# A change to a kernel

A Trainium2 kernel in raw Bass. Each change is traced through the code before it is run; then its result is given, and at the end why.

## The inputs

The reference program's inputs, by name, type and shape:

~~~text
L0_attn_x: float32 [1, 4096, 512]
L0_attn_w_qkv: float32 [1536, 512]
L0_attn_w_out: float32 [512, 512]
L0_attn_w_c1: float32 [128, 512]
L0_attn_w_c2: float32 [1, 128]
L0_ffn_w_gate: int8 [512, 2048]
L0_ffn_w_up: int8 [512, 2048]
L0_ffn_w_down: int8 [2048, 512]
L0_ffn_s_gate: float32 [2048]
L0_ffn_s_up: float32 [2048]
L0_ffn_s_down: float32 [512]
~~~

## The kernel

This version passes the check below. Parts that the changes do not touch are left out, as marked.

~~~python
from contextlib import ExitStack
import concourse.bass as bass
from concourse import mybir
F32 = mybir.dt.float32
F16 = mybir.dt.float16
BF16 = mybir.dt.bfloat16
I32 = mybir.dt.int32
ALU = mybir.AluOpType
ACT = mybir.ActivationFunctionType
AX = mybir.AxisListType
P = 128
EMB = 512
HEADS = 16
HEAD_DIM = EMB // HEADS
HALF = HEAD_DIM // 2
WINDOW = 64
INTER = 2048
EPS = 1e-5
SCALE = float(HEAD_DIM) ** -0.5
KC = EMB // P
TILE = 512
NB = TILE // P
HG = 4
NG = HEADS // HG
STEPS = NB * NG
X1_SCALE = 2.0 ** 10
PROB_BITS = 14
MASKED = -(2.0 ** 120)
EXPONENT_BITS = 0x7F800000
assert STEPS == INTER // P and WINDOW * 2 == P
def done(kind, instruction, steps=1):
    instruction.then_inc(kind[0], steps)
def wait(kind, eng, tile, n):
    sem, per_tile = kind
    value = tile * per_tile + (n + 1)
    if isinstance(value, int) and value <= 0:
        return
    eng.wait_ge(sem, value)
def free_view(ap, dims, offset=0):
    return bass.AP(ap.tensor, ap.offset + offset, [list(ap.ap[0])] + [list(d) for d in dims])
def build(nc, x, xT, w_qkvT, w_outT, w_gate, w_up, w_down, s_gate, s_up, s_down, rope, mask_mid, mask_first, unit,
# ... lines 42 to 44 left out
    S = x.shape[0]
    NT = S // TILE
    ctx = ExitStack()
    with ctx:
        def sb(name, shape, dt):
            return ctx.enter_context(nc.sbuf_tensor(name, shape, dt))
        def sem(name):
            return ctx.enter_context(nc.semaphore(name))
# ... lines 53 to 56 left out
        wd = sb("wd", [P, STEPS, EMB], F16)
        mask_tile = sb("mask_tile", [P, P], BF16)
        mask_start = sb("mask_start", [P, P], BF16)
        unit_rows = sb("unit_rows", [P, P], BF16)
        sdown = sb("sdown", [P, EMB], F32)
        tanh_scale = sb("tanh_scale", [P, STEPS], F32)
        fuse_scale = sb("fuse_scale", [P, STEPS], F32)
# ... lines 64 to 86 left out
        inv_sum = sb("inv_sum", [P, 2, HG], F32)
        x1 = sb("x1", [P, NB, EMB], F32)
        x1T = sb("x1T", [P, 2, KC, TILE], F16)
        fuse = sb("fuse", [P, STEPS, 2, TILE], F16)
        ffn_tmp = sb("ffn_tmp", [P, 2, TILE], F32)
        y = sb("y", [P, 2, EMB], F32)
        row_max = sb("row_max", [P, 2, 3, 4], F32)
        neg_max = sb("neg_max", [P, 2, 2, 4], F32)
        stats = sb("stats", [P, 4, 6], F32)
        mean_var = sb("mean_var", [P, 4, 2], F32)
        rstd = sb("rstd", [P, 4], F32)
        x_rows = qkT[:, 0:2, :, :].rearrange("p s h c -> p (s h c)").bitcast(F32).rearrange("p (b n) -> p b n", b=NB)
        fuse32 = fuse[:, :, :, :].rearrange("p s a t -> p (s a t)").bitcast(F32)
        ROPE_AT, SPLIT_AT = 8, (4, 12)
        rope_t = [fuse32[:, (ROPE_AT + i) * EMB:(ROPE_AT + i + 1) * EMB] for i in range(4)]
        split_flat = [fuse[:, :, :, :].rearrange("p s a t -> p (s a t)")[:, at * 2 * TILE:at * 2 * TILE + 2 * HEADS * P]
                      for at in SPLIT_AT]
        qk_split = [flat.rearrange("p (z h r d) -> p z h r d", z=2, h=HEADS, r=4) for flat in split_flat]
        x1_split = qkT[:, 2:4, :, :].rearrange("p s h c -> p (s h c)").rearrange("p (b z n) -> p b z n", b=NB, z=2)
        o_rows = v_own[:, :, :, :, :].rearrange("p b h z d -> p (b h z d)").bitcast(F32)\
            .rearrange("p (b n) -> p b n", b=NB)
        def halves(rows):
            return rows.bitcast(F16).rearrange("p (z h c) -> p z h c", z=2, h=HG)
        xT_slots = [halves(xT_sb[:, i, :, :].rearrange("p k t -> p (k t)")) for i in range(NB)]
        y_slots = [halves(y[:, i, :]) for i in range(2)]
        wu_slots = [wu[:, i, 0:2 * HG * P].rearrange("p (z h c) -> p z h c", z=2, h=HG) for i in range(2)]
        x1_slots = [halves(x1[:, i, :]) for i in range(NB)]
        wg_slots = [wg[:, i, 0:2 * HG * P].rearrange("p (z h c) -> p z h c", z=2, h=HG) for i in range(KC)]
        first_probsT = wg_slots + x1_slots
        FIRST_TURNED = len(first_probsT)
        next_xT = fuse32[:, 0:KC * TILE]
        rope_other = [fuse32[:, i * EMB:(i + 1) * EMB] for i in range(4)]
        wd32 = wd[:, :, :].rearrange("p s n -> p (s n)").bitcast(F32)
        first_x_rows = wd32[:, 0:NB * EMB].rearrange("p (b n) -> p b n", b=NB)
        first_rope_other = [wd32[:, (NB + i) * EMB:(NB + i + 1) * EMB] for i in range(4)]
        bank = [ctx.enter_context(nc.psum_tensor(f"bank{i}", [P, 512], F32)) for i in range(8)]
        bank32 = [b[:, :] for b in bank]
        S_BANKS, O_BANK = (4, 6, 5), 7
        FIRST_S_BANKS = (4, 1, 0)
        V_BANKS = (4, 6, 5, 7)
        FIRST_QK_BANKS = ((2, 3), (0, 1), (5, 6), (2, 3))
        FIRST_V_BANKS = (7, 1, 0, 3)
        FIRST_PROJ_BANKS = (2, 3, 6, 5)
        DOWN_BANKS = (5, 7)
        def ev(name, per_tile):
            return sem(name), per_tile
        v_done = ev("v_done", NB)
        qk_done = ev("qk_done", NB)
        scores_done = ev("scores_done", STEPS)
        pv_done = ev("pv_done", STEPS)
        gate_done = ev("gate_done", STEPS)
        up_done = ev("up_done", STEPS)
        down_done = ev("down_done", NB)
        proj_done = ev("proj_done", NB)
        v_high = ev("v_high", NB)
        qk_high = ev("qk_high", 4 * NB)
        fuse_high = ev("fuse_high", STEPS)
        exp_done = ev("exp_done", STEPS)
        probs_high = ev("probs_high", STEPS)
        tanh_done = ev("tanh_done", STEPS)
        x1_high = ev("x1_high", NB)
        k_carried = ev("k_carried", 1)
        tables_scaled = ev("tables_scaled", 1)
        rope_read = ev("rope_read", NB)
        rope_done = ev("rope_done", NB)
        qk_low = ev("qk_low", NB)
        first_qk_low = sem("first_qk_low")
        max_done = ev("max_done", STEPS)
        bias_done = ev("bias_done", STEPS)
        gated = ev("gated", STEPS)
        fused = ev("fused", STEPS)
        fuse_low = ev("fuse_low", STEPS)
        sum_inverted = ev("sum_inverted", STEPS)
        probs_ready = ev("probs_ready", STEPS)
        probs_low = ev("probs_low", STEPS)
        v_low = ev("v_low", NB)
        o_kept = ev("o_kept", STEPS // 2)
        down_read = ev("down_read", NB)
        ln2_chain = ev("ln2_chain", 4 * NB)
        y_ready = ev("y_ready", NB)
        proj_read = ev("proj_read", NB)
        ln1_chain = ev("ln1_chain", 3 * NB)
        x1_ready = ev("x1_ready", NB)
        x1_low = ev("x1_low", NB)
        x1_moved = ev("x1_moved", NB)
        rstd2 = ev("rstd2", NB)
        rstd1 = ev("rstd1", NB)
        xmax_found = ev("xmax_found", 1)
        xmax_spread = ev("xmax_spread", 1)
        scale_chain = ev("scale_chain", 8)
        qkT_in = [ev(f"qkT_in{j}", 32) for j in range(NB)]
        probsT_in = [ev(f"probsT_in{i}", 16 * STEPS // 4) for i in range(4)]
        first_probsT_in = [sem(f"first_probsT_in{i}") for i in range(FIRST_TURNED)]
        first_qkT_in = [[sem(f"first_qkT_in{j}_{g}") for g in range(2)] for j in range(NB)]
        v_cross_in = [ev(f"v_cross_in{j}", 32) for j in range(NB)]
        x1T_in = [ev(f"x1T_in{i}", 32) for i in range(2)]
        xT_in = [ev(f"xT_in{j}", 16) for j in range(NB)]
        passed = sem("passed")
        tables_in = sem("tables_in")
        rows_in = sem("rows_in")
        first_rows_in = sem("first_rows_in")
        y_moved = [sem(f"y_moved{i}") for i in range(2)]
        wout_in, wffn_in, const_in, sdown_in = sem("wout_in"), sem("wffn_in"), sem("const_in"), sem("sdown_in")
        wq_even_in = [sem(f"wq_even_in{k}") for k in range(KC)]
        wq_odd_in, wv_in = sem("wq_odd_in"), sem("wv_in")
        setup = sem("setup")
        SETUP_MAXIMA = KC + 1 + NB + 2
        pool_setup = sem("pool_setup")
        v_setup = sem("v_setup")
        v_spread = sem("v_spread")
        V_SETUP_STEPS = 9
        next_xT_in = sem("next_xT_in")
        consts_ready = sem("consts_ready")
        sdown_scaled = sem("sdown_scaled")
        fuse_inverted = sem("fuse_inverted")
        raw_const = y[:, :, :].rearrange("p a n -> p (a n)")
        s_raw = ffn_tmp[:, 0, 0:2 * STEPS]
        def wait_qkT(eng, a, j):
            if isinstance(a, int) and a == 0:
                for half in range(2):
                    eng.wait_ge(first_qkT_in[j][half], 32)
            else:
                wait(qkT_in[j], eng, a - 1, 31)
        def wait_qk_low(eng, a, j):
            if isinstance(a, int) and a == 0 and j < 2:
                eng.wait_ge(first_qk_low, j + 1)
            else:
                wait(qk_low, eng, a, j)
        def wait_x1T(eng, f, half):
            wait(x1T_in[half], eng, f, 31)
        def wait_xT(eng, a, j):
            wait(xT_in[j], eng, a, 15)
        def qk_banks(j, ffn):
            even, odd = (2 * (j % 2), 2 * (j % 2) + 1) if ffn else FIRST_QK_BANKS[j]
            return bank32[even], bank32[odd]
        def v_bank(j, ffn):
            return bank32[(V_BANKS if ffn else FIRST_V_BANKS)[j]]
        def proj_bank(j, ffn):
            return bank32[j if ffn else FIRST_PROJ_BANKS[j]]
        def s_bank(s, ffn):
            return bank32[S_BANKS[s % 3] if ffn or s >= 3 else FIRST_S_BANKS[s]]
        def split_place(s, ffn):
            return xT_slots[s % 2] if ffn else (y_slots + wu_slots)[s % 4]
        def probsT_place(s, ffn):
            return (xT_slots[2:] + y_slots)[s % 4] if ffn else first_probsT[s % FIRST_TURNED]
        def wait_probsT(eng, a, s, ffn):
            if ffn:
                wait(probsT_in[s % 4], eng, a - 1, 16 * (s // 4 + 1) - 1)
            else:
                eng.wait_ge(first_probsT_in[s % FIRST_TURNED], 16 * (s // FIRST_TURNED + 1))
        def wait_v_cross(eng, a, j):
            wait(v_cross_in[j], eng, a, 31)
        def rope_place(j, ffn):
            if j % 2 == 0:
                return rope_t
            return rope_other if ffn else first_rope_other
        def rows_place(ffn):
            return x_rows if ffn else first_x_rows
        def low_operands(j, i, ffn):
            z, odd = i // 2, i % 2
            part = slice(odd * HALF, (odd + 1) * HALF)
            twice = slice(2, 4) if z == 0 else slice(1, 4, 2)
            exact = free_view(rope_place(j, ffn)[2 * odd], [[HALF, HEADS], [0, 2], [1, HALF]], z * EMB // 2)
            high = free_view(qk_split[j % 2][:, z, 0, 0, part], [[P, HEADS], [0, 2], [1, HALF]])
            return qk_split[j % 2][:, z, :, twice, part], exact, high
        def probs_place(s, ffn):
            if ffn or s % 4 < 2:
                return probs[:, s % 2, :, :]
            return ffn_tmp[:, s % 2, :].rearrange("p (h c) -> p h c", h=HG)
        def bodies(eng, first, body):
            first()
            with eng.Fori(1, NT - 1) as t:
                body(t, True, True, True)
            body(NT - 1, True, True, False)
            body(NT, False, True, False)
        block = ctx.enter_context(nc.Block())
        @block.sync
        def _(sp):
            def load_xT(a, j, ffn=True):
                wait(*((pv_done, sp, a - 1, STEPS - 1) if ffn else (v_done, sp, a - 1, j)))
                src = xT.rearrange("(k p) s -> p k s", p=P)[:, :, bass.ds(a * TILE + j * P, P)]
                sp.dma_start(xT_sb[:, j, :, :], src).then_inc(xT_in[j][0], 16)
            def load_tables(a):
                wait(rope_read, sp, a - 1, NB - 1)
                src = rope[bass.ds(a * TILE, TILE), :].rearrange("(b p) c -> p b c", p=P)
                sp.dma_start(tables[:, :, :, :].rearrange("p b c i -> p b (c i)"), src).then_inc(tables_in, 16)
            def turn_qk(a, j):
                if j == 2 and not (isinstance(a, int) and a == 0):
                    for half in range(2):
                        wait_x1T(sp, a - 1, half)
                        sp.sem_inc(passed, 1)
                if j < 2:
# ... lines 279 to 282 left out
                for z, slot in ((0, j), (1, 2 * NB - 1 - j)):
                    sp.dma_start_transpose(qkT[:, slot, :, :], split_flat[j % 2][:, z * HEADS * P:(z + 1) * HEADS * P])\
                        .then_inc(qkT_in[j][0], 16)
            def first_turn_qk(j, half):
                if half == 0:
                    wait_qk_low(sp, 0, j)
                    sp.sem_inc(passed, 1)
                heads = slice(half * HEADS // 2, (half + 1) * HEADS // 2)
                for z, slot in ((0, j), (1, 2 * NB - 1 - j)):
                    at = (z * HEADS + heads.start) * P
                    sp.dma_start_transpose(qkT[:, slot, heads, :], split_flat[j % 2][:, at:at + HEADS * P // 2])\
                        .then_inc(first_qkT_in[j][half], 16)
            def cross_v(a, j):
                wait(v_low, sp, a, j)
                for part, b in ((slice(0, WINDOW), j), (slice(WINDOW, P), j + 1)):
                    sp.dma_start(v_cross[part, b, :, :, :].rearrange("p h z d -> p (h z d)"),
                                 v_own[part, j, :, :, :].rearrange("p h z d -> p (h z d)")).then_inc(v_cross_in[j][0], 16)
            def load_rows(a, j):
                if j == 0:
                    wait(scores_done, sp, a, 2 * NG - 1)
                sp.dma_start(x_rows[:, j, :], x[bass.ds(a * TILE + j * P, P), :]).then_inc(rows_in, 16)
            def turn_probs(a, s, ffn):
                wait(pv_done, sp, a, s - (4 if ffn else FIRST_TURNED))
                sp.sem_inc(passed, 1)
                if ffn and s in (2, 3):
                    sp.wait_ge(y_moved[s - 2], ((a - 1) * (NB // 2) + 1) * 16)
                    sp.sem_inc(passed, 1)
                wait(probs_low, sp, a, s)
                sp.sem_inc(passed, 1)
                sp.dma_start_transpose(probsT_place(s, ffn).rearrange("p z h c -> p (z h) c"),
                                       split_place(s, ffn).rearrange("p z h c -> p (z h c)"))\
                    .then_inc(probsT_in[s % 4][0] if ffn else first_probsT_in[s % FIRST_TURNED], 16)
            def turn_x1(f, j):
                wait(x1_low, sp, f, j)
                sp.sem_inc(passed, 1)
                sp.dma_start_transpose(x1T[:, :, :, j * P:(j + 1) * P].rearrange("p z k t -> p (z k) t"),
                                       x1_split[:, j, :, :].rearrange("p z n -> p (z n)")).then_inc(x1T_in[j // 2][0], 16)
            w_src = w_qkvT.rearrange("(k p) n -> p k n", p=P)
            load_xT(0, 0)
            for k in range(KC):
                sp.dma_start(wqkv[:, k, 0:EMB], w_src[:, k, 0:EMB]).then_inc(wq_even_in[k], 16)
            load_xT(0, 1)
            sp.dma_start(wqkv[:, :, EMB:2 * EMB], w_src[:, :, EMB:2 * EMB]).then_inc(wq_odd_in, 16)
            for src, dst in ((s_gate, s_raw[:, 0:STEPS]), (s_up, s_raw[:, STEPS:2 * STEPS])):
                sp.dma_start(dst, src).then_inc(const_in, 16)
            for j in range(2, NB):
                load_xT(0, j)
            load_tables(0)
            sp.dma_start(wqkv[:, :, 2 * EMB:], w_src[:, :, 2 * EMB:]).then_inc(wv_in, 16)
            sp.dma_start(next_xT.rearrange("p (k s) -> p k s", k=KC),
                         xT.rearrange("(k p) s -> p k s", p=P)[:, :, TILE:2 * TILE]).then_inc(next_xT_in, 16)
            sp.dma_start(sdown[:, :], s_down.to_broadcast([P, EMB])).then_inc(sdown_in, 16)
            sp.dma_start(wout[:, :, :], w_outT.rearrange("(k p) n -> p k n", p=P)).then_inc(wout_in, 16)
            sp.dma_start(first_x_rows, x[0:TILE, :].rearrange("(b p) n -> p b n", p=P)).then_inc(first_rows_in, 16)
            def first():
# ... lines 338 to 341 left out
                for s in range(STEPS):
# ... lines 343 to 352 left out
                    if s == 10:
                        load_tables(a + 1)
            def body(t, attn, ffn, more):
                a, f = t, t - 1
                if attn:
# ... lines 358 to 378 left out
        def _(pool):
# ... lines 380 to 386 left out
            def split_probs(a, s, ffn):
                wait(probs_high, pool, a, s)
                place = split_place(s, ffn)
                done(probs_low, pool.tensor_tensor(place[:, 1, :, :], probs_place(s, ffn), place[:, 0, :, :],
                                                   ALU.subtract))
            def split_fuse(f, s):
                wait(fuse_high, pool, f, s)
                done(fuse_low, pool.tensor_tensor(fuse[:, s, 1, :], ffn_tmp[:, s % 2, :], fuse[:, s, 0, :],
                                                  ALU.subtract))
            def spread_maximum(a):
                wait(xmax_found, pool, a - 1, 0)
                pool.sem_inc(passed, 1)
                done(xmax_spread, pool.partition_all_reduce(power[:, 0:1], largest[:, 0:1], P,
                                                            bass.bass_isa.ReduceOp.absmax))
            def keep_x1(a, j, ffn):
                wait(x1_ready, pool, a, j)
                pool.sem_inc(passed, 1)
                done(x1_moved, pool.tensor_copy(x1[:, j, :], rows_place(ffn)[:, j, :]))
            def split_low(a, j, ffn, parts=range(4)):
                for i in parts:
                    wait(qk_high, pool, a, 4 * j + i)
                    last = pool.tensor_tensor(*low_operands(j, i, ffn), ALU.subtract)
                if parts[-1] == 3:
                    done(qk_low, last, 1 if ffn or j > 2 else 3)
            def rope_sums(a, j, ffn):
                place = rope_place(j, ffn)
                wait(rope_read, pool, a, j)
                pool.tensor_tensor(place[0], place[0], place[1], ALU.subtract)
                done(rope_done, pool.tensor_tensor(place[2], place[2], place[3], ALU.add))
            def invert_deviation1(a, j):
                i = j % 2
                wait(ln1_chain, pool, a, 3 * j + 2)
                done(rstd1, pool.tensor_tensor(rstd[:, i:i + 1], mean_var[:, i, 1:2], half_power[:, :], ALU.pow))
            def first():
# ... lines 421 to 435 left out
                for src, dst in ((w_gate, wg), (w_up, wu)):
                    pool.dma_start(dst[:, :, :], src.rearrange("(k p) n -> p k n", p=P)).then_inc(wffn_in, 16)
                split_low(a + 1, 0, True)
                for j in range(2):
# ... lines 440 to 448 left out
                wait(qk_low, pool, a, NB - 1)
                pool.dma_start(wd[:, :, :], w_down.rearrange("(s p) n -> p s n", p=P)).then_inc(wffn_in, 16)
            def body(t, attn, ffn, more):
                a, f = t, t - 1
                if attn:
# ... lines 454 to 468 left out
                for j in range(NB):
                    i = 2 + j % 2
                    wait(ln2_chain, pool, f, 4 * j + 3)
                    done(rstd2, pool.tensor_tensor(rstd[:, i:i + 1], mean_var[:, i, 1:2], half_power[:, :], ALU.pow))
                    if attn:
# ... lines 474 to 478 left out
        def _(pe):
            def product(dst, pairs):
                for i, (lhsT, rhs) in enumerate(pairs):
                    last = pe.matmul(dst, lhsT, rhs, start=(i == 0), stop=(i == len(pairs) - 1))
                return last
            def qkv(j, part, dst, parts=range(KC)):
                cols = slice(part * EMB, (part + 1) * EMB)
                for k in parts:
                    last = pe.matmul(dst, xT_sb[:, j, k, :], wqkv[:, k, cols], start=(k == 0), stop=(k == KC - 1))
                return last
# ... lines 489 to 503 left out
            def project_odd(a, j, ffn, early=False, parts=range(KC)):
                if parts[0] == 0 and early:
                    wait(*((v_low, pe, a - 1, 2) if j == 0 else (proj_read, pe, a - 1, 1)))
                if j == 0 and not ffn:
                    pe.wait_ge(wq_odd_in, 16)
                last = qkv(j, 1, qk_banks(j, ffn)[1], parts)
                if parts[-1] == KC - 1:
                    done(qk_done, last)
# ... lines 512 to 528 left out
            def scores(a, s, ffn):
                b, g = s // NG, s % NG
                dst = s_bank(s, ffn)
                if not ffn:
# ... lines 533 to 541 left out
                    for quarter in range(4):
                        rows = slice(quarter * P // 4, (quarter + 1) * P // 4)
                        pe.matmul(dst[rows, :].rearrange("p (h c) -> p h c", h=HG), unit_rows[:, rows],
                                  free_view(mask[:, :], [[0, HG], [1, P]]), start=True, stop=False)
                    pe.wait_ge(first_qkT_in[b][g // 2], 32)
                elif g == 0:
                    wait_qkT(pe, a, b)
                if s == 0:
                    wait(k_carried, pe, a, 0)
                if ffn and s >= 3:
                    wait(probs_ready, pe, a, s - 3)
                elif ffn:
                    wait(v_low, pe, a, s)
                for h in range(HG):
                    head = HG * g + h
                    k_block = qkT[:, 2 * NB - 1 - b, head, :]
                    k_first = free_view(k_block, [[HEADS * P + WINDOW, 2], [1, WINDOW]])
                    for quarter, keys in enumerate((k_first, k_first, k_block, k_block)):
                        rows = slice(quarter * P // 4, (quarter + 1) * P // 4)
                        last = pe.matmul(dst[rows, h * P:(h + 1) * P], qkT[:, b, head, rows], keys,
                                         start=ffn, stop=ffn or h == HG - 1)
                done(scores_done, last)
            def weigh_v(a, s, ffn):
                b, g = s // NG, s % NG
                pair = s // 2
                wait_probsT(pe, a, s, ffn)
                if g == 0:
                    wait_v_cross(pe, a, b)
                if s == 0:
                    wait(v_low, pe, a, NB - 1 if ffn else 0)
                elif s % 2 == 0 and s:
                    wait(o_kept, pe, a, pair - 1)
                dst = bank32[O_BANK][:, (s % 2) * 2 * P:(s % 2 + 1) * 2 * P]
                for half, v in ((0, v_cross), (1, v_own)):
                    for z in range(2):
                        for h in range(HG):
                            weights = free_view(probsT_place(s, ffn)[:, 0, h, half * WINDOW:(half + 1) * WINDOW],
                                                [[HG * P, 2], [1, WINDOW]])
                            last = pe.matmul(dst[h * HEAD_DIM:(h + 1) * HEAD_DIM, half * P:(half + 1) * P],
                                             v[:, b, HG * g + h, z, :], weights, start=(z == 0), stop=(z == 1))
                done(pv_done, last)
            def inner(w, s, dst, rows=slice(0, TILE)):
                cols = slice(s * P, (s + 1) * P)
                return product(dst[:, rows], [(w[:, k, cols], x1T[:, z, k, rows]) for k in range(KC) for z in range(2)])
            def project_o(a, j, ffn):
                if j == 0 and not ffn:
                    pe.wait_ge(wout_in, 16)
                wait(o_kept, pe, a, 2 * j + 1)
                if ffn:
                    wait(fused if j % 2 else gated, pe, a - 1, STEPS - 2 + j // 2)
                else:
                    wait(*((rope_read, pe, a, NB - 1), (v_low, pe, a, NB - 1), (probs_ready, pe, a, STEPS - 3),
                           (probs_ready, pe, a, STEPS - 2))[j])
                done(proj_done, product(proj_bank(j, ffn), [(o_rows[:, j, k * P:(k + 1) * P], wout[:, k, :]) for k in range(KC)]))
            def down(f, j, attn):
                if j >= 2:
                    wait(down_read, pe, f, j - 2)
                elif attn:
                    wait(*((probs_ready, pe, f + 1, STEPS - 1) if j == 0 else (o_kept, pe, f + 1, STEPS // 2 - 1)))
                else:
                    wait(down_read, pe, f - 1, j + 2)
                rows = slice(j * P, (j + 1) * P)
                for s in range(STEPS):
                    if j == 0 and (s == 0 or s >= STEPS - 2):
                        wait(fuse_low, pe, f, STEPS - 3 if s == 0 else s)
                    for z in range(2):
                        last = pe.matmul(bank32[DOWN_BANKS[j % 2]], fuse[:, s, z, rows], wd[:, s, :],
                                         start=(s == 0 and z == 0), stop=(s == STEPS - 1 and z == 1))
                done(down_done, last)
            def warm_up():
                wait(k_carried, pe, 0, 0)
                zeros = qkT[:, 2 * NB, 0:HG, WINDOW:P]
                for _ in range(8):
                    pe.matmul(bank32[7][0:WINDOW, 0:HG * WINDOW].rearrange("p (h c) -> p h c", h=HG),
                              qkT[:, 2 * NB, 0, WINDOW:P], zeros, start=True, stop=True)
            def first():
                a, ffn = 0, False
                halves = (range(KC // 2), range(KC // 2, KC))
                warm_up()
                for j in range(2):
                    project_even(a, j, ffn)
                for j in range(2):
                    project_odd(a, j, ffn)
                project_even(a, 2, ffn)
                project_odd(a, 2, ffn)
                project_v(a, 0, ffn, halves[0])
                scores(a, 0, ffn)
                scores(a, 1, ffn)
                project_v(a, 0, ffn, halves[1])
                project_even(a, 3, ffn)
                for s in range(2, STEPS):
                    scores(a, s, ffn)
                    if s >= 8:
                        weigh_v(a, s - 8, ffn)
                    if s == 3:
                        project_odd(a, 3, ffn)
                    if 4 <= s < 10:
                        project_v(a, s // 2 - 1, ffn, halves[s % 2])
                    if s in (10, 11):
                        project_even(a + 1, 0, True, True, halves[s - 10])
                    if s == 12:
                        project_o(a, 0, ffn)
                    if s in (13, 14):
                        project_odd(a + 1, 0, True, True, halves[s - 13])
                    if s == 15:
                        project_even(a + 1, 1, True, True, halves[0])
                for s in range(8, STEPS):
# ... lines 649 to 660 left out
                project_o(a, NB - 1, ffn)
            def body(t, attn, ffn, more):
                a, f = t, t - 1
                if attn:
                    for j in range(2, NB):
                        project_even(a, j, ffn)
# ... lines 667 to 671 left out
                for s in range(STEPS):
                    gate_bank, up_bank = bank32[2 * (s % 2)], bank32[2 * (s % 2) + 1]
                    rows = slice(0, TILE)
                    if s == 0 and not attn:
                        wait(proj_read, pe, f, 1)
                        wait_x1T(pe, f, 0)
                        rows = slice(TILE // 2, TILE)
                        inner(wg, s, gate_bank, slice(0, TILE // 2))
                    if s == 0:
                        pe.wait_ge(wffn_in, 3 * 16)
                        for half in range(2):
                            wait_x1T(pe, f, half)
                    if s >= 2:
                        wait(gated, pe, f, s - 2)
# ... lines 686 to 719 left out
        def _(act):
            def copy(dst, src, scale=1.0):
                return act.activation(dst, src, ACT.Copy, scale=scale)
            def keep_fuse_high(f, s):
                wait(fused, act, f, s)
                done(fuse_high, copy(fuse[:, s, 0, :], ffn_tmp[:, s % 2, :]))
            def gate_tanh(f, s):
                wait(gate_done, act, f, s)
                if s >= 2:
                    wait(fuse_low, act, f, s - 2)
                done(tanh_done, act.activation(ffn_tmp[:, s % 2, :], bank32[2 * (s % 2)], ACT.Tanh,
                                                scale=tanh_scale[:, s:s + 1]))
            def split_high(a, j, ffn):
                wait(rope_done, act, a, j)
                if j >= 2:
                    wait_qkT(act, a, j - 2)
                for i in range(4):
                    z, odd = i // 2, i % 2
                    src = free_view(rope_place(j, ffn)[2 * odd], [[HALF, HEADS], [0, 2], [1, HALF]], z * EMB // 2)
                    twice = slice(0, 2) if z == 0 else slice(0, 4, 2)
                    done(qk_high, copy(qk_split[j % 2][:, z, :, twice, odd * HALF:(odd + 1) * HALF], src))
            def keep_v(a, j, ffn):
# ... lines 742 to 751 left out
                done(v_high, copy(v_own[:, j, :, 0, :], v_bank(j, ffn).rearrange("p (h d) -> p h d", h=HEADS),
                                  v_scale[:, 1:2]))
            def squares(dst, src, unused):
                act.activation(unused, src, ACT.Square, accum_out=dst).then_inc(v_setup, 1)
            def exponentials(a, s, ffn):
                wait(bias_done, act, a, s)
                wait(sum_inverted, act, a, s - 2)
                for h in range(HG):
                    unit = s_bank(s, ffn)[:, h * P:(h + 1) * P]
                    last = act.activation(unit, unit, ACT.Exp,
                                          bias=neg_max[:, s % 2, h // 3, h % 3:h % 3 + 1], scale=qk_scale[:, 2:3],
                                          accum_out=row_sum[:, s % 2, h:h + 1])
                done(exp_done, last)
            def keep_probs_high(a, s, ffn):
                if s == 0 and ffn:
                    wait(v_done, act, a, NB - 1)
                buffers = 2 if ffn else 4
                if s >= buffers:
                    wait_probsT(act, a, s - buffers, ffn)
                wait(probs_ready, act, a, s)
                done(probs_high, copy(split_place(s, ffn)[:, 0, :, :], probs_place(s, ffn)))
            def split_x1_high(a, j, ffn):
                wait(x1_ready, act, a, j)
                done(x1_high, copy(x1_split[:, j, 0, :], rows_place(ffn)[:, j, :], X1_SCALE))
            def first():
# ... lines 777 to 797 left out
                for j in range(NB):
                    split_x1_high(a, j, ffn)
            def body(t, attn, ffn, more):
                a, f = t, t - 1
                if attn:
# ... lines 803 to 830 left out
                for j in range(NB):
                    wait(y_ready, act, f, j)
                    dst = out[bass.ds(f * TILE + j * P, P), :]
                    act.dma_start(dst, y[:, j % 2, :]).then_inc(y_moved[j % 2], 16)
                if more:
                    split_high(a + 1, 0, ffn)
            act.dma_start(raw_const[:, 0:P], mask_first).then_inc(y_moved[0], 16)
            act.dma_start(raw_const[:, P:2 * P], mask_mid).then_inc(y_moved[1], 16)
            act.dma_start(raw_const[:, 2 * P:3 * P], unit).then_inc(const_in, 16)
            act.wait_ge(consts_ready, 1)
            copy(warm[:, :], tanh_scale[:, 0:1])
            bodies(act, first, body)
            for i in range(2):
                act.wait_ge(y_moved[i], 16 * (1 + NT * NB // 2))
        @block.vector
        def _(dve):
# ... lines 847 to 849 left out
                def table(i):
                    return free_view(tables[:, j, i, :], [[0, 2 * HEADS], [1, HALF]])
# ... lines 852 to 863 left out
            def rope_sums(a, j, ffn):
                place = rope_place(j, ffn)
                wait(rope_read, dve, a, j)
                dve.tensor_tensor(place[0], place[0], place[1], ALU.subtract)
                done(rope_done, dve.tensor_tensor(place[2], place[2], place[3], ALU.add))
            def first_split_low(j):
                for i in range(4):
                    wait(qk_high, dve, 0, 4 * j + i)
                    last = dve.tensor_tensor(*low_operands(j, i, False), ALU.subtract)
                last.then_inc(first_qk_low, 1)
            def split_v(a, j, ffn):
                wait(v_high, dve, a, j)
                done(v_low, dve.scalar_tensor_tensor(out=v_own[:, j, :, 1, :],
                                                      in0=v_bank(j, ffn).rearrange("p (h d) -> p h d", h=HEADS),
                                                      scalar=v_scale[:, 1:2], in1=v_own[:, j, :, 0, :],
                                                      op0=ALU.mult, op1=ALU.subtract))
            def weights(a, s, ffn):
                wait(exp_done, dve, a, s)
                done(sum_inverted, dve.reciprocal(inv_sum[:, s % 2, :], row_sum[:, s % 2, :]))
                wait(sum_inverted, dve, a, s)
                inverse = free_view(inv_sum[:, s % 2, :], [[1, HG], [0, P]])
                wait(probs_low, dve, a, s - 2 if ffn else s - 4)
                units = s_bank(s, ffn).rearrange("p (h c) -> p h c", h=HG)
                done(probs_ready, dve.scalar_tensor_tensor(out=probs_place(s, ffn), in0=units, scalar=2.0 ** PROB_BITS,
                                                            in1=inverse, op0=ALU.mult, op1=ALU.mult))
            def keep_o(a, pair):
                wait(pv_done, dve, a, 2 * pair + 1)
                b, g = pair // 2, 2 * (pair % 2)
                parts = bank32[O_BANK].rearrange("p (q z c) -> p q c z", q=4, z=2)
                done(o_kept, dve.tensor_reduce(o_rows[:, b, g * P:(g + 2) * P].rearrange("p (q c) -> p q c", q=4),
                                               parts, AX.X, ALU.add))
            def maxima(a, s, ffn):
                wait(scores_done, dve, a, s)
                if not ffn:
                    done(max_done, dve.tensor_reduce(row_max[:, s % 2, 0:2, 0:2],
                                                     s_bank(s, ffn).rearrange("p (i r c) -> p i r c", i=2, r=2),
# ... lines 900 to 902 left out
                for h in range(HG):
                    unit = s_bank(s, ffn)[:, h * P:(h + 1) * P]
                    last = dve.tensor_tensor_reduce(out=unit, in0=unit, in1=mask_tile[:, :], scale=1.0, scalar=MASKED,
                                                    op0=ALU.add, op1=ALU.max, accum_out=row_max[:, s % 2, h // 2, h % 2:h % 2 + 1])
                done(max_done, last)
            def bias(a, s):
                wait(max_done, dve, a, s)
                done(bias_done, dve.tensor_scalar(neg_max[:, s % 2, :, 0:3], row_max[:, s % 2, :, 0:2],
                                                   qk_scale[:, 3:4], None, ALU.mult))
            def swiglu(f, s):
                tmp = ffn_tmp[:, s % 2, :]
                wait(tanh_done, dve, f, s)
                done(gated, dve.scalar_tensor_tensor(out=tmp, in0=tmp, scalar=1.0, in1=bank32[2 * (s % 2)],
                                                      op0=ALU.add, op1=ALU.mult))
                wait(up_done, dve, f, s)
                wait(gated, dve, f, s)
                done(fused, dve.scalar_tensor_tensor(out=tmp, in0=bank32[2 * (s % 2) + 1],
                                                      scalar=fuse_scale[:, s:s + 1], in1=tmp,
                                                      op0=ALU.mult, op1=ALU.mult))
            def add_x(a, j, ffn):
                wait(proj_done, dve, a, j)
                scale = v_scale[:, 0:1] if ffn else first_unscale[:, :]
                rows = rows_place(ffn)[:, j, :]
                done(proj_read, dve.scalar_tensor_tensor(out=rows, in0=proj_bank(j, ffn), scalar=scale, in1=rows,
                                                          op0=ALU.mult, op1=ALU.add))
            def moments(chain, tile, first, rows, i):
                done(chain, dve.bn_stats(stats[:, i, :], rows))
                wait(chain, dve, tile, first)
                dve.memset(wait_taker[:, :], 0.0)
                done(chain, dve.bn_aggr(mean_var[:, i, :], stats[:, i, :]))
                wait(chain, dve, tile, first + 1)
                done(chain, dve.tensor_scalar(mean_var[:, i, 1:2], mean_var[:, i, 1:2], EPS, None, ALU.add))
            def take_x1(a, j, ffn):
                if j == 0 and ffn:
                    dve.wait_ge(rows_in, a * 16 * NB)
                elif j == 0:
                    dve.wait_ge(first_rows_in, 16)
                add_x(a, j, ffn)
            def start_x1(a, j, ffn):
                wait(proj_read, dve, a, j)
                moments(ln1_chain, a, 3 * j, rows_place(ffn)[:, j, :], j % 2)
            def finish_x1(a, j, ffn):
                wait(rstd1, dve, a, j)
                rows = rows_place(ffn)[:, j, :]
                done(x1_ready, dve.tensor_scalar(rows, rows, mean_var[:, j % 2, 0:1],
                                                  rstd[:, j % 2:j % 2 + 1], ALU.subtract, ALU.mult))
            def split_x1(a, j, ffn):
                wait(x1_high, dve, a, j)
                done(x1_low, dve.scalar_tensor_tensor(out=x1_split[:, j, 1, :], in0=rows_place(ffn)[:, j, :], scalar=X1_SCALE,
                                                       in1=x1_split[:, j, 0, :], op0=ALU.mult, op1=ALU.subtract))
            def start_y(f, j):
                rows_y, i = y[:, j % 2, :], 2 + j % 2
                wait(down_done, dve, f, j)
                dve.wait_ge(y_moved[j % 2], (f * (NB // 2) + (j // 2 + 1)) * 16)
                done(down_read, dve.tensor_tensor(rows_y, bank32[DOWN_BANKS[j % 2]], sdown[:, :], ALU.mult))
                if j == 0:
                    wait(x1_moved, dve, f, NB - 1)
                wait(down_read, dve, f, j)
                done(ln2_chain, dve.tensor_tensor(rows_y, rows_y, x1[:, j, :], ALU.add))
                wait(ln2_chain, dve, f, 4 * j)
                moments(ln2_chain, f, 4 * j + 1, rows_y, i)
            def finish_y(f, j):
                rows_y, i = y[:, j % 2, :], 2 + j % 2
                wait(rstd2, dve, f, j)
                done(y_ready, dve.tensor_scalar(rows_y, rows_y, mean_var[:, i, 0:1], rstd[:, i:i + 1],
                                                 ALU.subtract, ALU.mult))
            def tile_maximum(a):
                for j in range(NB):
                    wait_xT(dve, a + 1, j)
                done(xmax_found, dve.tensor_reduce(largest[:, 0:1], xT_sb[:, :, :, :].rearrange("p j k t -> p (j k t)"),
                                                   AX.X, ALU.max, apply_absolute_value=True))
            def next_scales(a, ffn):
                big, bits = power[:, 0:1], power[:, 0:1].bitcast(I32)
                if ffn:
                    wait(xmax_spread, dve, a - 1, 0)
                done(scale_chain, dve.tensor_scalar(big, big if ffn else power[:, 4:5], 1e-12, None, ALU.max))
                wait(scale_chain, dve, a, 0)
                done(scale_chain, dve.tensor_scalar(bits, bits, EXPONENT_BITS, None, ALU.bitwise_and))
                wait(scale_chain, dve, a, 1)
                done(scale_chain, dve.tensor_tensor(wider[:, :], big, last_power[:, :], ALU.max))
                wait(scale_chain, dve, a, 2)
                dve.tensor_copy(last_power[:, :], big)
                done(scale_chain, dve.tensor_tensor(new_scale[:, 0:1], wider[:, :], power[:, 1:2], ALU.mult))
                wait(scale_chain, dve, a, 3)
                dve.tensor_scalar(qk_scale[:, 2:3], new_scale[:, 0:1], new_scale[:, 0:1], SCALE, ALU.mult, ALU.mult)
                done(scale_chain, dve.reciprocal(new_scale[:, 1:2], new_scale[:, 0:1]))
                wait(scale_chain, dve, a, 4)
                dve.tensor_scalar(qk_scale[:, 3:4], qk_scale[:, 2:3], -1.0, None, ALU.mult)
                done(scale_chain, dve.tensor_tensor(carry_scale[:, :], qk_scale[:, 0:1], new_scale[:, 1:2], ALU.mult))
                wait(scale_chain, dve, a, 5)
                done(scale_chain, dve.tensor_copy(qk_scale[:, 0:2], new_scale[:, :]))
                done(scale_chain, dve.tensor_tensor(v_scale[:, :], new_scale[:, :], v_ratio[:, :], ALU.mult))
            def start_tables(a):
                dve.wait_ge(tables_in, (a + 1) * 16)
                flat = tables[:, :, :, :].rearrange("p b c i -> p (b c i)")
                done(tables_scaled, dve.tensor_scalar(flat, flat, qk_scale[:, 1:2], None, ALU.mult))
                wait(tables_scaled, dve, a, 0)
            def attention_step(a, s, ffn):
                if ffn and s >= 4 and s % 2 == 0:
                    keep_o(a, s // 2 - 2)
                early = ffn and s % 2
                if early:
                    weights(a, s, ffn)
                if s + 1 < STEPS:
                    maxima(a, s + 1, ffn)
                    bias(a, s + 1)
                if not early and (s or not ffn):
                    weights(a, s, ffn)
            before = qkT[:, 2 * NB, :, WINDOW:P]
            def carry_keys(a):
                wait(scale_chain, dve, a - 1, 7)
                wait_qkT(dve, a - 1, NB - 1)
                done(k_carried, dve.tensor_scalar(before, qkT[:, NB, :, WINDOW:P], carry_scale[:, :], None, ALU.mult))
            def first_ropes(a):
                start_tables(a)
                for j in range(2):
                    rope_products(a, j, True)
                    rope_sums(a, j, True)
            def first():
# ... lines 1022 to 1076 left out
                split_x1(a, 3, ffn)
                dve.tensor_scalar(power[:, 2:3].bitcast(I32), power[:, 2:3].bitcast(I32), EXPONENT_BITS, None, ALU.bitwise_and)\
                    .then_inc(fuse_inverted, 1)
                dve.wait_ge(fuse_inverted, 1)
                dve.reciprocal(fuse_inv[:, :], power[:, 2:3]).then_inc(fuse_inverted, 1)
                dve.wait_ge(sdown_in, 16)
                dve.tensor_scalar(sdown[:, :], sdown[:, :], power[:, 2:3], 2.0 ** 18, ALU.mult, ALU.mult)\
                    .then_inc(sdown_scaled, 1)
                dve.wait_ge(fuse_inverted, 2)
                dve.tensor_scalar(fuse_scale[:, :], fuse_scale[:, :], fuse_inv[:, :],
                                  0.5 * 2.0 ** -18 / X1_SCALE ** 2, ALU.mult, ALU.mult)
            def body(t, attn, ffn, more):
                a, f = t, t - 1
                if attn:
                    for j in range(1, NB):
                        if j > 1:
                            rope_products(a, j, ffn)
                            rope_sums(a, j, ffn)
                        if j == NB - 1:
                            maxima(a, 0, ffn)
                            bias(a, 0)
                        split_v(a, j - 1, ffn)
                    weights(a, 0, ffn)
                    split_v(a, NB - 1, ffn)
                for s in range(STEPS):
                    if s:
                        swiglu(f, s - 1)
                    if attn:
                        attention_step(a, s, ffn)
                swiglu(f, STEPS - 1)
                if attn:
                    keep_o(a, STEPS // 2 - 2)
                    for j in range(NB + 2):
                        if j < NB:
                            take_x1(a, j, ffn)
                            start_x1(a, j, ffn)
                        if j == 1:
                            keep_o(a, STEPS // 2 - 1)
                        if 1 <= j <= NB:
                            finish_x1(a, j - 1, ffn)
                        if j >= 2:
                            split_x1(a, j - 2, ffn)
                    if more:
                        tile_maximum(a)
                start_y(f, 0)
                if more:
                    next_scales(a, ffn)
                for j in range(1, NB):
                    start_y(f, j)
                    finish_y(f, j - 1)
                finish_y(f, NB - 1)
                if more:
                    carry_keys(a + 1)
                    first_ropes(a + 1)
            def first_v_bounds():
                roots, bits = power[:, 3:5], power[:, 3:5].bitcast(I32)
                dve.wait_ge(v_spread, 1)
                dve.tensor_scalar(power[:, 2:3], power[:, 2:3], 1e-12, None, ALU.max)
                dve.tensor_scalar(bits, bits, 1, EXPONENT_BITS, ALU.logical_shift_right, ALU.bitwise_and)\
                    .then_inc(v_setup, 1)
                dve.wait_ge(v_setup, 4)
                dve.tensor_scalar(roots, roots, 2.0 ** 64, 2.0 ** -40, ALU.mult, ALU.max).then_inc(v_setup, 1)
                dve.reciprocal(v_ratio[:, 0:1], power[:, 1:2]).then_inc(v_setup, 1)
            def first_v_scale():
                dve.wait_ge(v_setup, 6)
                dve.scalar_tensor_tensor(out=wider[:, :], in0=power[:, 3:4], scalar=0.125, in1=v_ratio[:, 0:1],
                                         op0=ALU.mult, op1=ALU.mult).then_inc(v_setup, 1)
                dve.wait_ge(v_setup, 7)
                dve.reciprocal(v_ratio[:, 1:2], wider[:, :])
                dve.tensor_scalar(v_ratio[:, 0:1], wider[:, :], 2.0 ** -PROB_BITS, None, ALU.mult).then_inc(v_setup, 1)
                dve.wait_ge(v_setup, 8)
                dve.tensor_tensor(v_scale[:, :], qk_scale[:, 0:2], v_ratio[:, :], ALU.mult).then_inc(v_setup, 1)
                dve.wait_ge(v_setup, V_SETUP_STEPS)
                dve.tensor_copy(first_unscale[:, :], v_scale[:, 0:1]).then_inc(v_setup, 1)
            count = [SETUP_MAXIMA - 2]
            def chained(instruction):
                count[0] += 1
                instruction.then_inc(setup, 1)
                dve.wait_ge(setup, count[0])
            dve.memset(row_max[:, :, :, :].rearrange("p i r c -> p (i r c)"), 0.0)
            dve.memset(v_cross[WINDOW:P, 0, :, :, :].rearrange("p h z d -> p (h z d)"), 0.0)
            done(k_carried, dve.memset(before, 0.0))
            def x_maximum(j):
                wait_xT(dve, 0, j)
                dve.tensor_reduce(x_max[:, j:j + 1], xT_sb[:, j, :, :].rearrange("p k t -> p (k t)"), AX.X, ALU.max,
                                  apply_absolute_value=True).then_inc(setup, 1)
            for k in range(KC):
                dve.wait_ge(wq_even_in[k], 16)
                dve.tensor_reduce(part_max[:, k:k + 1], wqkv[:, k, 0:EMB], AX.X, ALU.max,
                                  apply_absolute_value=True).then_inc(setup, 1)
            for j in range(2):
                x_maximum(j)
            dve.wait_ge(wq_odd_in, 16)
            dve.tensor_reduce(part_max[:, KC:KC + 1], wqkv[:, :, EMB:2 * EMB], AX.XY, ALU.max,
                              apply_absolute_value=True).then_inc(setup, 1)
            for j in range(2, NB):
# ... lines 1173 to 1178 left out
            for i in range(2):
                dve.wait_ge(y_moved[i], 16)
            dve.tensor_copy(mask_start[:, :], raw_const[:, 0:P])
            dve.tensor_copy(mask_tile[:, :], raw_const[:, P:2 * P])
            dve.tensor_copy(unit_rows[:, :], raw_const[:, 2 * P:3 * P])
            dve.tensor_scalar(tanh_scale[:, :], s_raw[:, 0:STEPS], 0.5 / X1_SCALE, None, ALU.mult)
            dve.tensor_tensor(fuse_scale[:, :], s_raw[:, 0:STEPS], s_raw[:, STEPS:2 * STEPS], ALU.mult)\
                .then_inc(consts_ready, 1)
            dve.wait_ge(pool_setup, 2)
            big = power[:, 0:2]
            chained(dve.tensor_scalar(big, big, 1e-12, None, ALU.max))
            chained(dve.tensor_scalar(big.bitcast(I32), big.bitcast(I32), EXPONENT_BITS, None, ALU.bitwise_and))
            dve.tensor_copy(last_power[:, :], power[:, 0:1])
            chained(dve.tensor_scalar(power[:, 1:2], power[:, 1:2], 0.125, None, ALU.mult))
            chained(dve.tensor_tensor(qk_scale[:, 0:1], power[:, 0:1], power[:, 1:2], ALU.mult))
            dve.tensor_scalar(qk_scale[:, 2:3], qk_scale[:, 0:1], qk_scale[:, 0:1], SCALE, ALU.mult, ALU.mult)
            chained(dve.reciprocal(qk_scale[:, 1:2], qk_scale[:, 0:1]))
            dve.tensor_scalar(qk_scale[:, 3:4], qk_scale[:, 2:3], -1.0, None, ALU.mult)
            dve.wait_ge(consts_ready, 1)
            dve.tensor_reduce(largest[:, 2:3], fuse_scale[:, :], AX.X, ALU.max,
                              apply_absolute_value=True).then_inc(v_setup, 1)
            bodies(dve, first, body)
_OUT = (1, 4096, 512)
def kernel(L0_attn_x, L0_attn_w_qkv, L0_attn_w_out, L0_attn_w_c1, L0_attn_w_c2, L0_ffn_w_gate, L0_ffn_w_up,
# ... lines 1203 to 1220 left out
    earlier = np.where(key > row, 0.0, MASKED)
    nothing = np.full((WINDOW, WINDOW), MASKED)
# ... lines 1223 to 1241 left out
    args = [nc.dram_tensor(n, a.shape, mybir.dt.from_np(a.dtype), kind="ExternalInput").ap()
            for n, a in arrays.items()]
    out = nc.dram_tensor("out", (n_rows, EMB), F32, kind="ExternalOutput").ap()
# ... lines 1245 to 1248 left out
~~~

## The check

Each version is built for the chip and then run in the instruction-level simulator with its race detector on. The run must end, and the outputs must be finite and agree with the reference within bounds. A version can fail by a data race, a semaphore race, a deadlock, NaN or inf, wrong values, a read of memory that it has not written, or a refusal by the build. The simulator fills memory that was never written with NaN and refuses most reads of bytes that still belong to an earlier tile.

## Change 1, to the kernel above

~~~diff
--- before.py
+++ after.py
@@ -128,6 +128,8 @@
         FIRST_V_BANKS = (7, 1, 0, 3)
         FIRST_PROJ_BANKS = (2, 3, 6, 5)
         DOWN_BANKS = (5, 7)
+        LAST_HALVES = (slice(0, EMB // 2), slice(EMB // 2, EMB))
+        LAST_BANKS = (6, 7)
         def ev(name, per_tile):
             return sem(name), per_tile
         v_done = ev("v_done", NB)
@@ -137,6 +139,8 @@
         gate_done = ev("gate_done", STEPS)
         up_done = ev("up_done", STEPS)
         down_done = ev("down_done", NB)
+        last_half_done = sem("last_half_done")
+        last_half_read = sem("last_half_read")
         proj_done = ev("proj_done", NB)
         v_high = ev("v_high", NB)
         qk_high = ev("qk_high", 4 * NB)
@@ -601,12 +605,17 @@
                 else:
                     wait(down_read, pe, f - 1, j + 2)
                 rows = slice(j * P, (j + 1) * P)
-                for s in range(STEPS):
-                    if j == 0 and (s == 0 or s >= STEPS - 2):
-                        wait(fuse_low, pe, f, STEPS - 3 if s == 0 else s)
-                    for z in range(2):
-                        last = pe.matmul(bank32[DOWN_BANKS[j % 2]], fuse[:, s, z, rows], wd[:, s, :],
-                                         start=(s == 0 and z == 0), stop=(s == STEPS - 1 and z == 1))
+                ending = not attn and j == NB - 1
+                for cols in LAST_HALVES if ending else (slice(0, EMB),):
+                    dst = bank32[LAST_BANKS[LAST_HALVES.index(cols)] if ending else DOWN_BANKS[j % 2]]
+                    for s in range(STEPS):
+                        if j == 0 and (s == 0 or s >= STEPS - 2):
+                            wait(fuse_low, pe, f, STEPS - 3 if s == 0 else s)
+                        for z in range(2):
+                            last = pe.matmul(dst[:, cols], fuse[:, s, z, rows], wd[:, s, cols],
+                                             start=(s == 0 and z == 0), stop=(s == STEPS - 1 and z == 1))
+                    if ending and cols == LAST_HALVES[0]:
+                        last.then_inc(last_half_done, 1)
                 done(down_done, last)
             def warm_up():
                 wait(k_carried, pe, 0, 0)
@@ -961,6 +970,28 @@
                 done(ln2_chain, dve.tensor_tensor(rows_y, rows_y, x1[:, j, :], ALU.add))
                 wait(ln2_chain, dve, f, 4 * j)
                 moments(ln2_chain, f, 4 * j + 1, rows_y, i)
+            def start_last_y(f):
+                j = NB - 1
+                i = 2 + j % 2
+                dve.wait_ge(y_moved[j % 2], (f * (NB // 2) + (j // 2 + 1)) * 16)
+                for half, cols in enumerate(LAST_HALVES):
+                    rows_y = y[:, j % 2, cols]
+                    if half == 0:
+                        dve.wait_ge(last_half_done, 1)
+                    else:
+                        wait(down_done, dve, f, j)
+                    dve.tensor_tensor(rows_y, bank32[LAST_BANKS[half]][:, cols], sdown[:, cols], ALU.mult)\
+                        .then_inc(last_half_read, 1)
+                    dve.wait_ge(last_half_read, 2 * half + 1)
+                    dve.tensor_tensor(rows_y, rows_y, x1[:, j, cols], ALU.add).then_inc(last_half_read, 1)
+                    dve.wait_ge(last_half_read, 2 * half + 2)
+                    last = dve.bn_stats(stats[:, 2 + half, :], rows_y)
+                done(ln2_chain, last, 2)
+                wait(ln2_chain, dve, f, 4 * j + 1)
+                dve.memset(wait_taker[:, :], 0.0)
+                done(ln2_chain, dve.bn_aggr(mean_var[:, i, :], stats[:, 2:4, :].rearrange("p a n -> p (a n)")))
+                wait(ln2_chain, dve, f, 4 * j + 2)
+                done(ln2_chain, dve.tensor_scalar(mean_var[:, i, 1:2], mean_var[:, i, 1:2], EPS, None, ALU.add))
             def finish_y(f, j):
                 rows_y, i = y[:, j % 2, :], 2 + j % 2
                 wait(rstd2, dve, f, j)
@@ -1121,9 +1152,12 @@
                 start_y(f, 0)
                 if more:
                     next_scales(a, ffn)
-                for j in range(1, NB):
+                for j in range(1, NB if attn else NB - 1):
                     start_y(f, j)
                     finish_y(f, j - 1)
+                if not attn:
+                    finish_y(f, NB - 2)
+                    start_last_y(f)
                 finish_y(f, NB - 1)
                 if more:
                     carry_keys(a + 1)
~~~

### Trace

1. The hunks in order.
- Constants: `LAST_HALVES` (columns 0:256 and 256:512) and `LAST_BANKS = (6, 7)`.
- Two semaphores: `last_half_done` and `last_half_read`.
- `down`: for `ending = not attn and j == NB - 1` it runs two column loops, into bank 6 and then bank 7. Otherwise it runs one loop over 0:512.
- `start_last_y`: a new VectorE routine on y slot 1, x1 block 3, stats rows 2 and 3, `mean_var` row 3, `ln2_chain` and `y_moved[1]`.
- VectorE body: for `attn` False the loop stops at j=2, then come `finish_y(f, 2)`, `start_last_y(f)` and `finish_y(f, 3)`.

2. When does the new path run? S=4096 and TILE=512 give NT=8. `bodies` runs first, t=1..6 in Fori, body(7, True, True, False) and body(8, False, True, False). Only the last has `attn` False, with f=7 a plain integer. In every other body `cols` is `slice(0, EMB)` and `dst` is `bank32[DOWN_BANKS[j % 2]]`, with the same start and stop flags as before. The conditional expression does not evaluate `LAST_HALVES.index(cols)` there. `cols == LAST_HALVES[0]` compares slices by value and is guarded by `ending`.

3. PE order at f=7. j=0 uses bank 5, j=1 bank 7 and j=2 bank 5 after `down_read` of j=0. j=3 executes `wait(down_read, pe, f, j - 2)`, value 7*4+2=30. That is the PSUM read in `start_y(7, 1)`, the last reader of bank 7. So the second half may write bank 7.

4. Who last held bank 6? In the attention of tile 7 it serves `V_BANKS[1]` and then scores with s%3==1: s=1, 4, 7, 10, 13. For s=13 the last accesses are ScalarE's Exp in place and VectorE's read in `weights`, which increments `probs_ready`. In body(7), `down` for j=0 executed `wait(probs_ready, pe, f + 1, STEPS - 1)`, the count after s=15. VectorE is strict FIFO and posts that increment after s=13's, and s=13's read itself followed `exp_done`. PE therefore holds an order over both engines before body(8). Within body(8) the gate and up products use banks 0 to 3 (`2 * (s % 2)` and the next). The unseen lines of PE's body and of `project_v` cannot be read here, but with `ffn` True every bank helper printed gives bank 6 only to V and score work, both of which belong to attention. Bank 6 is free.

5. Can halves collide in a bank? While VectorE reads bank 6 for half 0, PE writes bank 7. While VectorE reads bank 5 for j=2, PE writes bank 6. The Trainium skill's PSUM page makes a collision a matter of bank and quadrant, and these are different banks. ScalarE's printed tail of the body has only output DMAs. Each half's first matmul has start=True, clearing the bits of its own bank only, so neither half's group loses its bits. Thirty-two matmuls per half, K=128, N=256: the output is [128, 256] fp32, 1 KiB inside one bank. The fp16 operands `fuse[:, s, z, rows]` and `wd[:, s, cols]` cover the same products as before.

6. Semaphores from PE. Half 0's last matmul increments `last_half_done` to 1; half 1's last matmul increments `down_done` once, to 7*4+4=32. The routine waits for `last_half_done` 1 and then `wait(down_done, dve, 7, 3)`, value 32. `last` is a fresh instruction in each half, so no increment is put on the wrong one. MATMULs complete in program order, so each increment covers its half.

7. `y_moved[1]`: the value is (7*2 + 2)*16 = 256. Increments are 16 from the mask load, 14*16 from tiles 0 to 6, and 16 for j=1 of tile 7, total 256. The j=3 DMA cannot add early, since it waits for `y_ready` of j=3. Could this wait hang, now standing before the PSUM wait? It needs ScalarE's DMA of j=1, which needs `finish_y(7, 1)`; the loop issued that at j=2. It closes there.

8. `last_half_read` by hand. Half 0: multiply gives 1, wait 1; add gives 2, wait 2; bn_stats. Half 1: multiply gives 3, wait 2*1+1=3; add gives 4, wait 4; bn_stats. Only VectorE increments it, and each wait needs all increments issued before it. Every read-after-write on y has a completed writer, which the skill's VectorE page requires because DRAIN does not make it safe.

9. `ln2_chain` for f=7: the base is 112. j=0..2 add 12, giving 124. The second bn_stats adds 2: 126. The wait at 4*3+1 needs 112+14=126. bn_aggr gives 127; the wait at 4*3+2 needs 127. The EPS add gives 128, which is what Pool's `wait(ln2_chain, pool, f, 4 * j + 3)` needs. Could Pool start early on the doubled increment? Its threshold is 128, beyond 126, so no.

10. Does anyone miss the `down_read` increment of j=3? Besides the wait in `start_y` for its own increment, its printed waits are j-2 within a tile and `down_read(f - 1, j + 2)` of the previous tile. At f=7 the latter asks for tile 6, which still went through `start_y(6, 3)`. No tile follows 7, so no hang arises from it.

11. Stats rows. Row 2 served j=2. Its bn_aggr was waited for before the EPS add (`wait(chain, dve, tile, first + 1)`), so overwriting row 2 is ordered. Row 3 served j=1, earlier still. Half 0's bn_stats carries no increment; is row 2 complete when bn_aggr reads it? The second bn_stats follows it in VectorE's strict FIFO and its increment was waited for; between them also stand two waited instructions, and the memset to `wait_taker` is interposed as in `moments`. Row 2 is complete.

12. Are the statistics right? Each bn_stats sees 256 columns, within the 512 already used, and writes six values. `stats[:, 2:4, :]` is contiguous, 12 values per partition, a list of two groups. bn_aggr already combines what one six-value record holds; joining two records over disjoint halves gives mean and variance of all 512 columns. The Trainium skill does not say how bn_aggr's records are counted; the single-record call flattened in the same [P, n] form is consistent with this use. That operand is the least supported point.

13. `mean_var[:, 3]` and `rstd[:, 3]`: previous readers are Pool's pow for j=1 and `finish_y(7, 1)`. The latter waited for `rstd2` of j=1 and was issued before the new routine. Pool's j=3 pow comes after 128, hence after that reader. Moving `finish_y(7, 2)` ahead only waits for `rstd2` of j=2, which needs `ln2_chain` 124, already issued. `y_ready` still rises in order 0,1,2,3.

14. Remaining operands. `x1[:, 3, cols]` is covered by the `x1_moved` wait in `start_y(f, 0)`. `sdown[:, cols]` was written long before. The multiply has one PSUM input and one SBUF input, legal for VectorE; fp32 everywhere. Halves 0:256 and 256:512 cover all of y slot 1, x1 and sdown, and `finish_y` reads the whole row after both adds. Two more semaphores bring the printed count to about 104, under the 256 on the core, of which some are reserved.

15. Weighing: no printed line leaves an unordered access or an unreachable count. The riskiest new access is PE's write to bank 6, closed by `wait(probs_ready, pe, f + 1, STEPS - 1)` in the body before; the second is the 12-value bn_aggr input. The forecast is that the version passes.

Verdict before the run: it passes the check (chance of passing: 92 in 100).

### Result

The version passed the check. It also gave the right result on a Trainium2 chip.

## Why change 1 passed

A near version failed with a data race:

~~~text
PsumBankConflict: PSUM bank conflict (core 0): DVE READ(bank7) and the earlier PE WRITE(bank7) both use PSUM bank 7, partitions 0-31, and nothing orders them: the earlier instruction is PE instruction #7792 and engine DVE is only synchronized with PE instructions through #7760.
Prior Instruction I-4576 :  PE Matmult out=[dt.float32@bank7_set+256:[[512, 128], [1, 256]]] in=[dt.float16@wd_set+7936:[[8192, 128], [1, 256]], dt.float16@fuse_set+16256:[[16384, 128], [1, 128]]] start_tensor_calc=False stop_tensor_calc=True tile_size=(128, 128) tile_position=(0, 0)  update:S[down_done]++1
[cut]
~~~

From that version to this one:

~~~diff
--- before.py
+++ after.py
@@ -130,4 +130,5 @@
         DOWN_BANKS = (5, 7)
         LAST_HALVES = (slice(0, EMB // 2), slice(EMB // 2, EMB))
+        LAST_BANKS = (6, 7)
         def ev(name, per_tile):
             return sem(name), per_tile
@@ -607,9 +608,10 @@
                 ending = not attn and j == NB - 1
                 for cols in LAST_HALVES if ending else (slice(0, EMB),):
+                    dst = bank32[LAST_BANKS[LAST_HALVES.index(cols)] if ending else DOWN_BANKS[j % 2]]
                     for s in range(STEPS):
                         if j == 0 and (s == 0 or s >= STEPS - 2):
                             wait(fuse_low, pe, f, STEPS - 3 if s == 0 else s)
                         for z in range(2):
-                            last = pe.matmul(bank32[DOWN_BANKS[j % 2]][:, cols], fuse[:, s, z, rows], wd[:, s, cols],
+                            last = pe.matmul(dst[:, cols], fuse[:, s, z, rows], wd[:, s, cols],
                                              start=(s == 0 and z == 0), stop=(s == STEPS - 1 and z == 1))
                     if ending and cols == LAST_HALVES[0]:
@@ -979,5 +981,5 @@
                     else:
                         wait(down_done, dve, f, j)
-                    dve.tensor_tensor(rows_y, bank32[DOWN_BANKS[j % 2]][:, cols], sdown[:, cols], ALU.mult)\
+                    dve.tensor_tensor(rows_y, bank32[LAST_BANKS[half]][:, cols], sdown[:, cols], ALU.mult)\
                         .then_inc(last_half_read, 1)
                     dve.wait_ge(last_half_read, 2 * half + 1)
~~~

The change could most easily have broken where `start_last_y` reads half 0 while PE computes half 1. VectorE starts on `last_half_done`, which only covers the first column loop. Different columns are no protection: the PSUM page of the Trainium skill says two engines collide on the same bank and quadrant whatever the columns. `LAST_BANKS = (6, 7)` keeps them apart: VectorE reads bank 6 while PE writes bank 7.

The near version put both halves in `bank32[DOWN_BANKS[j % 2]]`, bank 7 for j=3. Its message names a PE write at `bank7_set+256`, 256 columns wide, with `update:S[down_done]++1`: the last matmul of half 1. VectorE was synchronized only through #7760, and 7792 - 7760 = 32, exactly the 16 * 2 matmuls of half 1. The VectorE side is likely half 0's `tensor_tensor`; that part of the message is cut.

Both banks are free at first write. The last printed use of bank 6 is score step 13 of tile 7, finished before `wait(probs_ready, pe, f + 1, STEPS - 1)` passed in body(7). Bank 7 is released by `wait(down_read, pe, f, j - 2)`, value 30. The version passed the check and ran right on the chip.

The trace in hindsight. The forecast was right. Step 5 decided it: bank 6 is read while bank 7 is written, judged by bank and not by columns. Steps 3 and 4 supply the release of each bank. Recounted and correct: `down_read` 30, `y_moved` 256, `ln2_chain` 124, 126, 127 and 128, and 104 semaphores. Step 4 partly rested on left-out PE lines, and step 12 on a guess about how `bn_aggr` takes a 12-value input. The right result in the check and on the chip settles the second doubt for this use; the simulator reported no conflict on bank 6.

To carry over. When a matmul output is split so that another engine can read one part while PE computes the next, check that the parts lie in different PSUM banks (or quadrants), and that each bank's previous readers are waited for; disjoint columns of one bank do not suffice.
